# A change to a kernel

A Trainium2 kernel in raw Bass. Each change is traced through the code before it is run; then its result is given, and at the end why.

## The inputs

From the reference program:

~~~python
kernel_name = 'mk_conv_seq_d2_conv_nchw256_r2_4aa511'
~~~

The reference program's inputs, by name, type and shape:

~~~text
x: float32 [4, 128, 32, 32]
L0_conv_g_w: float32 [64, 128]
L0_conv_g_b: float32 [64]
L0_conv_theta_w: float32 [64, 128]
L0_conv_theta_b: float32 [64]
L0_conv_phi_w: float32 [64, 128]
L0_conv_phi_b: float32 [64]
L0_conv_out_w: float32 [128, 64]
L0_conv_out_b: float32 [128]
L1_conv_theta_w: float32 [128, 128]
L1_conv_theta_b: float32 [128]
L1_conv_phi_w: float32 [128, 128]
L1_conv_phi_b: float32 [128]
L1_conv_conv1_w: float32 [128, 128]
L1_conv_conv1_b: float32 [128]
~~~

## The kernel

This version passes the check below. Parts that the changes do not touch are left out, as marked.

~~~python
from contextlib import ExitStack
import concourse.bass as bass
from concourse import mybir
F32 = mybir.dt.float32
F32R = mybir.dt.float32r
BF16 = mybir.dt.bfloat16
ALU = mybir.AluOpType
ACT = mybir.ActivationFunctionType
AX = mybir.AxisListType
IMAGES = 4
C = 128
CI = 64
PIX = 1024
TILE = 128
TILES = PIX // TILE
BANK = 512
GROUPS = PIX // BANK
GT = TILES // GROUPS
PIECES = 4
CHUNKS_PER_PIECE = TILES // PIECES
# ... lines 21 to 32 stand in the diff
            return ctx.enter_context(nc.sbuf_tensor(name, shape, dt))
        def sem(name):
            return ctx.enter_context(nc.semaphore(name))
        pg_w = sb("pg_w", [C, C])
        w = sb("w", [C, W_COLS])
        wi = sb("wi", [CI, I_COLS])
        pg_b = sb("pg_b", [C, C])
        phi_w = sb("phi_w", [C, C])
        phi_b = sb("phi_b", [C, 1])
        T_w_hi, T_w_lo = sb("T_w_hi", [C, C], F32R), sb("T_w_lo", [C, C], F32R)
# ... lines 43 to 49 stand in the diff
        pgT = sb("pgT", [C, TILES, C])
        MT = sb("MT", [CI, C])
        R = sb("R", [CI, C])
        AT = sb("AT", [C, C])
        AT_hi, AT_lo = sb("AT_hi", [C, C], F32R), sb("AT_lo", [C, C], F32R)
        d = sb("d", [C, 1])
        Z = sb("Z", [C, PIX])
        Z_hi, Z_lo = sb("Z_hi", [C, PIX], F32R), sb("Z_lo", [C, PIX], F32R)
        Zres = sb("Zres", [C, PIX])
        T_hi, T_lo = sb("T_hi", [C, PIX], F32R), sb("T_lo", [C, PIX], F32R)
        Phi_hi, Phi_lo = sb("Phi_hi", [C, PIX], F32R), sb("Phi_lo", [C, PIX], F32R)
        V_hi, V_lo = sb("V_hi", [C, TILES * C], F32R), sb("V_lo", [C, TILES * C], F32R)
        negmax = sb("negmax", [C, TILES])
        den = sb("den", [C, TILES])
        rden = sb("rden", [C, TILES])
        P = sb("P", [C, 2, PIX])
        PT_hi = sb("PT_hi", [C, GROUPS, TILES, BANK], F32R)
        PT_lo = sb("PT_lo", [C, GROUPS, TILES, BANK], F32R)
        attended = sb("attended", [C, GROUPS, BANK])
        result = sb("result", [C, GROUPS, BANK])
        ring = ctx.enter_context(nc.psum_tensor("ring", [C, 2, PIX], F32))
# ... lines 71 to 76 stand in the diff
            sem(n + "_loaded") for n in ("pg_w", "pg_b", "wi", "w"))
        first_loaded = [sem(f"first_loaded{h}") for h in range(HALVES)]
        x_loaded = sem("x_loaded")
        idle_ready = sem("idle_ready")
        identity_ready, pad_ready, table_ready = sem("identity_ready"), sem("pad_ready"), sem("table_ready")
        phi_w_ready, w_hi, w_lo = sem("phi_w_ready"), sem("w_hi"), sem("w_lo")
        pg_ready, pg_copied = sem("pg_ready"), sem("pg_copied")
        m_ready, m_copied = sem("m_ready"), sem("m_copied")
        r_ready, r_copied = sem("r_ready"), sem("r_copied")
        a_ready, a_copied = sem("a_ready"), sem("a_copied")
        x_hi, x_lo, a_lo, z_hi, z_lo = (sem(n) for n in ("x_hi", "x_lo", "a_lo", "z_hi", "z_lo"))
# ... lines 88 to 100 stand in the diff
        def half_chunks(h):
# ... lines 102 to 112 stand in the diff
                sp.dma_start(X_first[:, columns(h)], x[0, :, columns(h)]).then_inc(first_loaded[h], 16)
            sp.dma_start(wi[:, :], inner).then_inc(wi_loaded, 16)
            sp.dma_start(X[:, :], x[1]).then_inc(x_loaded, 16)
            def load(b):
                sp.wait_ge(z_ready, b)
                sp.dma_start(X[:, :], x[b]).then_inc(x_loaded, 16)
            def store(b):
                for g in range(GROUPS):
                    sp.wait_ge(result_ready, b * GROUPS + g + 1)
                    sp.dma_start(out[b, :, columns(g)], result[:, g, :]).then_inc(stored[g], 16)
            with sp.Fori(0, IMAGES - 2) as b:
# ... lines 124 to 132 stand in the diff
                for j in chunks:
                    mm = nc.tensor.matmul(to[:, j * C:(j + 1) * C], source[:, j * TILE:(j + 1) * TILE],
                                          pg_w[:, :], start=True, stop=True)
                return mm
            def phi_g(b):
                pe.wait_ge(x_loaded, b * 16)
                phi_g_chunks(ring[:, PG_SLOT, :], X, range(TILES)).then_inc(pg_ready, 1)
            def inner_chunks(chunks):
                for j in chunks:
                    mm = nc.tensor.matmul(ring[0:CI, M_SLOT, 0:CI], pgT[:, j, CI:C], pgT[:, j, 0:CI],
                                          start=(j == 0), stop=(j == TILES - 1))
                return mm
            def inner_product(b):
                pe.wait_ge(pg_copied, b + 1)
                inner_chunks(range(TILES)).then_inc(m_ready, 1)
            def out_times_inner(b):
                pe.wait_ge(m_copied, b + 1)
                nc.tensor.matmul(small[:, 0:C], MT[:, :], wi[:, I_O:I_O + C],
                                 start=True, stop=True).then_inc(r_ready, 1)
            def fold(b):
                pe.wait_ge(r_copied, b + 1)
                nc.tensor.matmul(small[:, 0:C], wi[:, I_T:I_T + C], R[:, :], start=True, stop=False)
                nc.tensor.matmul(small[:, 0:C], identity[:, :], identity[:, :], start=False, stop=True)
                nc.tensor.matmul(small[:, C:C + 1], R[:, :], wi[:, I_TB:I_TB + 1],
                                 start=True, stop=True).then_inc(a_ready, 1)
            def conv_half(slot, weight, source, h, done):
                nc.tensor.matmul(ring[:, slot, columns(h)], weight, source[:, columns(h)],
                                 start=True, stop=True).then_inc(done, 1)
            def three_passes(slot, lefts, rights, done):
                (left_hi, left_lo), (right_hi, right_lo) = lefts, rights
                for n, (left, right) in enumerate(((left_hi, right_hi), (left_hi, right_lo), (left_lo, right_hi))):
                    for h in range(GROUPS):
                        mm = nc.tensor.matmul(ring[:, slot, columns(h)], left, right[:, columns(h)],
                                              start=(n == 0), stop=(n == 2))
                mm.then_inc(done, 1)
            def values(b):
                pe.wait_ge(probs_ready, b * TILES + 4)
                for j in range(TILES):
# ... lines 171 to 176 stand in the diff
            def turn(b, t, h, first=False):
                if h == 0:
                    pe.wait_ge(probs_normed, b * TILES + t + 1)
                if not first:
                    pe.wait_ge(turned_lo, (b * TILES + t - 1) * HALVES + h + 1)
                for j in half_range(h):
# ... lines 183 to 198 stand in the diff
                    for n, (left, right) in enumerate(((V_hi, PT_hi), (V_hi, PT_lo), (V_lo, PT_hi))):
                        mm = nc.tensor.matmul(numer[:, :], left[:, chunk], right[:, g, j, :],
                                              start=(j == 0 and n == 0), stop=(j == TILES - 1 and n == 2))
# ... lines 202 to 208 stand in the diff
                phi_g_chunks(ring[:, PG_SLOT, :], X_first, half_range(h)).then_inc(half["pg"] if h == 0 else pg_ready, 1)
            for h in range(HALVES):
                pe.wait_ge(half["pg_copied"] if h == 0 else pg_copied, 1)
                mm = inner_chunks(half_range(h))
            mm.then_inc(m_ready, 1)
            pe.wait_ge(x_loaded, 16)
            phi_g_chunks(turned, X, range(0, 2))
            pe.wait_ge(pad_ready, 1)
# ... lines 217 to 223 stand in the diff
            for h in range(HALVES):
                conv_half(AX_SLOT, AT[:, :], X_first, h, half["ax"])
            pe.wait_ge(phi_w_ready, 2)
            pe.wait_ge(half["z"], 1)
            conv_half(T_SLOT, w[:, W_T:W_T + C], Z, 0, half["t"])
            pe.wait_ge(z_ready, 1)
# ... lines 230 to 270 stand in the diff
                    out_times_inner(b + 1)
                scores(4)
                turn(b, 3, 0)
                values(b)
                turn(b, 3, 1)
                if has_next:
                    fold(b + 1)
# ... lines 278 to 290 stand in the diff
                attend(b, 0, 1)
                turn(b, 5, 1)
                if has_next:
                    pe.wait_ge(z_ready, b + 2)
                else:
                    pe.wait_ge(v_lo, b + 1)
# ... lines 297 to 318 stand in the diff
            act.dma_start(pg_b[:, :], pg_bias.broadcast_to([C, C])).then_inc(pg_b_loaded, 16)
            act.dma_start(w[:, :], weights).then_inc(w_loaded, 16)
            act.wait_ge(table_ready, 1)
            nc.scalar.activation(table[:, :], table[:, :], ACT.Exp)
            def copy_m(b):
                act.wait_ge(m_ready, b + 1)
                nc.scalar.activation(MT[:, 0:CI], ring[0:CI, M_SLOT, 0:CI], ACT.Copy,
                                     scale=1.0 / PIX).then_inc(m_copied, 1)
            def copy_r(b):
                act.wait_ge(r_ready, b + 1)
                nc.scalar.activation(R[:, :], small[0:CI, 0:C], ACT.Copy).then_inc(r_copied, 1)
            def copy_a(b, to):
                act.wait_ge(a_ready, b + 1)
                nc.scalar.activation(d[:, :], small[:, C:C + 1], ACT.Identity, bias=w[:, B_O:B_O + 1])
                nc.scalar.activation(to[:, :], small[:, 0:C], ACT.Copy).then_inc(a_copied, 1)
            def high_x(b, first):
                act.wait_ge(x_loaded, b * 16)
                if not first:
                    act.wait_ge(ax_ready, b - 1)
                nc.scalar.activation(X_hi[:, :], X[:, :], ACT.Copy).then_inc(x_hi, 1)
            def make_z(b, first):
                act.wait_ge(zres_ready, b * GROUPS)
                act.wait_ge(v_ready, b)
                if not first:
                    act.wait_ge(z_lo, b - 1)
                act.wait_ge(ax_ready, b)
                nc.scalar.activation(Z[:, :], ring[:, AX_SLOT, :], ACT.Identity, bias=d[:, :]).then_inc(z_ready, 1)
            def high_z(b, first):
                act.wait_ge(z_ready, b + 1)
                if not first:
                    act.wait_ge(phi_ready, b - 1)
                nc.scalar.activation(Z_hi[:, :], Z[:, :], ACT.Copy).then_inc(z_hi, 1)
            def high(hi, slot, bias, cols, done):
                nc.scalar.activation(hi[:, cols], ring[:, slot, cols], ACT.Identity, bias=bias).then_inc(done, 1)
            def high_t(b):
                act.wait_ge(t_ready, b)
                act.wait_ge(scores_ready, b * TILES)
                high(T_hi, T_SLOT, w[:, B_T:B_T + 1], slice(0, PIX), t_hi)
            def high_phi(b):
                act.wait_ge(phi_ready, b)
                high(Phi_hi, PHI_SLOT, phi_b[:, :], slice(0, PIX), phi_hi)
            def high_v(b, has_prev):
                if has_prev:
                    act.wait_ge(pieces_done, b * PIECES * GROUPS)
                act.wait_ge(v_ready, b + 1)
                nc.scalar.activation(V_hi[:, :], ring[:, V_SLOT, :], ACT.Copy).then_inc(v_hi, 1)
            def exps(b, t, has_prev):
                if t >= 2 or has_prev:
                    act.wait_ge(turned_ready, (b * TILES + t - 1) * HALVES)
                act.wait_ge(max_ready, b * TILES + t + 1)
                nc.scalar.activation(P[:, t % 2, :], ring[:, S_SLOT[t], :], ACT.Exp, bias=negmax[:, t:t + 1],
                                     accum_out=den[:, t:t + 1]).then_inc(probs_ready, 1)
            def high_turned(b, t, h, has_prev=False):
                g, k = divmod(t, GT)
                if has_prev and k == 0 and h == 0:
                    act.wait_ge(pieces_done, (b - 1) * PIECES * GROUPS + (g + 1) * PIECES)
                act.wait_ge(turned_ready, (b * TILES + t) * HALVES + h + 1)
                nc.scalar.activation(PT_hi[:, g, half_chunks(h), k * TILE:(k + 1) * TILE],
                                     turned[:, columns(h)].rearrange("p (j r) -> p j r", j=CHUNKS_PER_HALF),
                                     ACT.Copy).then_inc(turned_hi, 1)
            def copy_numer(b, g):
                act.wait_ge(pieces_done, (b * GROUPS + g + 1) * PIECES)
                act.wait_ge(zres_ready, b * GROUPS + g + 1)
                nc.scalar.activation(attended[:, g, :], numer[:, :], ACT.Copy).then_inc(numer_copied, 1)
            def high_t_half(h):
                act.wait_ge(half["t"], h + 1)
                high(T_hi, T_SLOT, w[:, B_T:B_T + 1], columns(h), half["t_hi"])
            def high_phi_half(h):
                act.wait_ge(half["phi"], h + 1)
                high(Phi_hi, PHI_SLOT, phi_b[:, :], columns(h), half["phi_hi"])
            act.wait_ge(w_loaded, 16)
            nc.scalar.activation(T_w_hi[:, :], w[:, W_T:W_T + C], ACT.Copy).then_inc(w_hi, 1)
# ... lines 391 to 417 stand in the diff
                    if t == 2:
# ... lines 419 to 436 stand in the diff
        def _(dve):
            nc.vector.memset(idle[:, :], 0.0).then_inc(idle_ready, 1)
            nc.vector.memset(table[:, :], 0.0).then_inc(table_ready, 1)
            def copy_pg_chunks(source, chunks, count, done):
                nc.vector.tensor_tensor(pgT[:, chunks, :], source.rearrange("p (j c) -> p j c", j=count),
                                        pg_b[:, :].rearrange("p (a c) -> p a c", a=1).broadcast_to([C, count, C]),
                                        ALU.add).then_inc(done, 1)
            def copy_pg(b):
                dve.wait_ge(pg_ready, b + 1)
                copy_pg_chunks(ring[:, PG_SLOT, :], slice(0, TILES), TILES, pg_copied)
            def low_a(b):
                dve.wait_ge(a_copied, b + 1)
                nc.vector.tensor_tensor(AT_lo[:, :], small[:, 0:C], AT_hi[:, :].bitcast(F32),
                                        ALU.subtract).then_inc(a_lo, 1)
            def low(lo, hi, slot, bias, cols, done):
                nc.vector.scalar_tensor_tensor(out=lo[:, cols], in0=ring[:, slot, cols], scalar=bias,
                                               in1=hi[:, cols].bitcast(F32), op0=ALU.add,
                                               op1=ALU.subtract).then_inc(done, 1)
            def low_t(b):
                dve.wait_ge(t_hi, b)
                low(T_lo, T_hi, T_SLOT, w[:, B_T:B_T + 1], slice(0, PIX), t_lo)
            def low_phi(b):
                dve.wait_ge(phi_hi, b)
                low(Phi_lo, Phi_hi, PHI_SLOT, phi_b[:, :], slice(0, PIX), phi_lo)
            def low_v(b):
                dve.wait_ge(v_hi, b + 1)
                nc.vector.tensor_tensor(V_lo[:, :], ring[:, V_SLOT, :], V_hi[:, :].bitcast(F32),
                                        ALU.subtract).then_inc(v_lo, 1)
            def row_max(b, t):
                dve.wait_ge(scores_ready, b * TILES + t + 1)
                nc.vector.tensor_reduce(negmax[:, t:t + 1], ring[:, S_SLOT[t], :], AX.X, ALU.max,
                                        negate=True).then_inc(max_ready, 1)
            def norm(b, t):
                dve.wait_ge(probs_ready, b * TILES + t + 1)
                nc.vector.reciprocal(rden[:, t:t + 1], den[:, t:t + 1]).then_inc(rden_ready, 1)
                dve.wait_ge(rden_ready, b * TILES + t + 1)
                nc.vector.tensor_scalar(P[:, t % 2, :], P[:, t % 2, :], rden[:, t:t + 1], None,
                                        ALU.mult).then_inc(probs_normed, 1)
            def low_turned(b, t, h):
                g, k = divmod(t, GT)
                rows = slice(k * TILE, (k + 1) * TILE)
                dve.wait_ge(turned_hi, (b * TILES + t) * HALVES + h + 1)
                nc.vector.tensor_tensor(PT_lo[:, g, half_chunks(h), rows],
# ... lines 480 to 489 stand in the diff
                low(T_lo, T_hi, T_SLOT, w[:, B_T:B_T + 1], columns(h), t_lo if h else half["t_lo"])
            def low_phi_half(h):
                dve.wait_ge(half["phi_hi"], h + 1)
                low(Phi_lo, Phi_hi, PHI_SLOT, phi_b[:, :], columns(h), phi_lo if h else half["phi_lo"])
            dve.wait_ge(pg_b_loaded, 16)
            for h in range(HALVES):
                dve.wait_ge(half["pg"] if h == 0 else pg_ready, 1)
# ... lines 497 to 524 stand in the diff
                    norm(b, t)
                    if t == 4:
                        low_v(b)
                    if t == 7 and has_next:
                        low_t(b + 1)
                    low_turned(b, t - 1, 1)
                    if not has_next:
                        continue
                    if t == 4:
# ... lines 534 to 544 stand in the diff
            nc.gpsimd.memset(identity[:, :], 0.0).then_inc(identity_ready, 1)
            pool.wait_ge(identity_ready, 1)
            nc.gpsimd.affine_select(out=identity[:, :], in_=identity[:, :], compare_op=ALU.not_equal, fill=1.0,
                                    base=0, pattern=[[-1, C]], channel_multiplier=1).then_inc(identity_ready, 1)
            def residual(b, g):
                nc.gpsimd.tensor_tensor(Zres[:, columns(g)], Z[:, columns(g)],
                                        w[:, B_C:B_C + 1].broadcast_to([C, BANK]), ALU.add).then_inc(zres_ready, 1)
            def low_x(b):
                pool.wait_ge(x_hi, b)
                nc.gpsimd.tensor_tensor(X_lo[:, :], X[:, :], X_hi[:, :].bitcast(F32),
                                        ALU.subtract).then_inc(x_lo, 1)
            def low_z(b):
                pool.wait_ge(z_hi, b)
                nc.gpsimd.tensor_tensor(Z_lo[:, :], Z[:, :], Z_hi[:, :].bitcast(F32),
                                        ALU.subtract).then_inc(z_lo, 1)
# ... lines 560 to 566 left out
            nc.gpsimd.tensor_tensor(T_w_lo[:, :], w[:, W_T:W_T + C], T_w_hi[:, :].bitcast(F32),
                                    ALU.subtract).then_inc(w_lo, 1)
            nc.gpsimd.tensor_tensor(phi_w_lo[:, :], phi_w[:, :], phi_w_hi[:, :].bitcast(F32),
                                    ALU.subtract).then_inc(w_lo, 1)
            pool.wait_ge(z_ready, 1)
            for g in range(GROUPS):
# ... lines 573 to 575 left out
            def finish(b, g):
                pool.wait_ge(numer_copied, b * GROUPS + g + 1)
                nc.gpsimd.tensor_tensor(result[:, g, :], attended[:, g, :], Zres[:, columns(g)],
                                        ALU.add).then_inc(result_ready, 1)
            def image(b, has_next):
                for g in range(GROUPS):
                    finish(b - 1, g)
                    pool.wait_ge(stored[g], b * 16)
                    residual(b, g)
                    if g == 0 and has_next:
                        low_x(b + 1)
                if has_next:
                    low_z(b + 1)
# ... lines 589 to 615 left out
~~~

## The check

Each version is built for the chip and then run in the instruction-level simulator with its race detector on. The run must end, and the outputs must be finite and agree with the reference within bounds. A version can fail by a data race, a semaphore race, a deadlock, NaN or inf, wrong values, a read of memory that it has not written, or a refusal by the build. The simulator fills memory that was never written with NaN and refuses most reads of bytes that still belong to an earlier tile.

## Change 1, to the kernel above

~~~diff
--- before.py
+++ after.py
@@ -21,12 +21,14 @@
 HALVES = PIX // BANK
 CHUNKS_PER_HALF = TILES // HALVES
 PIECES_PER_HALF = PIECES // HALVES
+LAST_COLS = BANK - TILE
+LAST_EARLY = 5
 W_T, W_P, W_C = 0, C, 2 * C
 B_T, B_P, B_C, B_O = 3 * C, 3 * C + 1, 3 * C + 2, 3 * C + 3
 W_COLS = 3 * C + 4
 I_T, I_O, I_TB = 0, C, 2 * C
 I_COLS = 2 * C + 1
-WARM_UP = 7
+WARM_UP = 28
 def build(nc, x, pg_weights, pg_bias, inner, weights, out):
     with ExitStack() as ctx:
         def sb(name, shape, dt=F32):
@@ -43,7 +45,7 @@
         phi_w_hi, phi_w_lo = sb("phi_w_hi", [C, C], F32R), sb("phi_w_lo", [C, C], F32R)
         identity = sb("identity", [C, C])
         table = sb("table", [C, 1])
-        idle = sb("idle", [C, BANK], BF16)
+        idle = sb("idle", [C, C], BF16)
         X_first = sb("X_first", [C, PIX])
         X = sb("X", [C, PIX])
         X_hi, X_lo = sb("X_hi", [C, PIX], F32R), sb("X_lo", [C, PIX], F32R)
@@ -71,6 +73,8 @@
         turned = ctx.enter_context(nc.psum_tensor("turned", [C, PIX], F32))
         numer = ctx.enter_context(nc.psum_tensor("numer", [C, BANK], F32))
         small = ctx.enter_context(nc.psum_tensor("small", [C, BANK], F32))
+        last_rows = small[:, 0:LAST_COLS]
+        last_tile = ring[:, 0, 0:TILE]
         S_SLOT = [1, 0, 1, 1, 0, 0, 0, 1]
         PG_SLOT, M_SLOT, V_SLOT, AX_SLOT, T_SLOT, PHI_SLOT = 0, 0, 1, 1, 0, 1
         pg_w_loaded, pg_b_loaded, wi_loaded, w_loaded = (
@@ -88,13 +92,14 @@
         ax_ready, t_ready, t_hi, phi_ready, phi_hi = (
             sem(n) for n in ("ax_ready", "t_ready", "t_hi", "phi_ready", "phi_hi"))
         z_ready, zres_ready, t_lo, phi_lo = sem("z_ready"), sem("zres_ready"), sem("t_lo"), sem("phi_lo")
-        half = {n: sem("half_" + n) for n in ("pg", "pg_copied", "ax", "z", "t", "t_hi", "t_lo", "phi", "phi_hi", "phi_lo")}
+        half = {n: sem("half_" + n) for n in ("pg", "pg_copied", "next_pg", "next_copied", "ax", "z", "t", "t_hi", "t_lo", "phi", "phi_hi", "phi_lo")}
         v_ready, v_hi, v_lo = sem("v_ready"), sem("v_hi"), sem("v_lo")
         scores_ready, max_ready, probs_ready = sem("scores_ready"), sem("max_ready"), sem("probs_ready")
         rden_ready, probs_normed = sem("rden_ready"), sem("probs_normed")
         turned_ready, turned_hi, turned_lo = sem("turned_ready"), sem("turned_hi"), sem("turned_lo")
         pieces_done, numer_copied, result_ready = sem("pieces_done"), sem("numer_copied"), sem("result_ready")
         stored = [sem(f"stored{g}") for g in range(GROUPS)]
+        last_stored = sem("last_stored")
         block = ctx.enter_context(nc.Block())
         def columns(h):
             return slice(h * BANK, (h + 1) * BANK)
@@ -102,11 +107,11 @@
             return slice(h * CHUNKS_PER_HALF, (h + 1) * CHUNKS_PER_HALF)
         def half_range(h):
             return range(h * CHUNKS_PER_HALF, (h + 1) * CHUNKS_PER_HALF)
-        def over_images(eng, image):
-            image(0, False, True)
+        def over_images(eng, first_image, image):
+            first_image()
             with eng.Fori(1, IMAGES - 1) as b:
-                image(b, True, True)
-            image(IMAGES - 1, True, False)
+                image(b, True)
+            image(IMAGES - 1, False)
         @block.sync
         def _(sp):
             for h in range(HALVES):
@@ -124,9 +129,14 @@
                 load(b + 2)
                 store(b)
             store(IMAGES - 2)
-            store(IMAGES - 1)
+            parts = ((0, slice(0, BANK)), (1, slice(0, LAST_COLS)), (1, slice(LAST_COLS, BANK)))
+            for n, (g, cols) in enumerate(parts):
+                sp.wait_ge(result_ready, (IMAGES - 1) * GROUPS + n + 1)
+                sp.dma_start(out[IMAGES - 1, :, g * BANK + cols.start:g * BANK + cols.stop],
+                             result[:, g, cols]).then_inc(last_stored, 16)
             for g in range(GROUPS):
-                sp.wait_ge(stored[g], 16 * IMAGES)
+                sp.wait_ge(stored[g], 16 * (IMAGES - 1))
+            sp.wait_ge(last_stored, 16 * len(parts))
         @block.tensor
         def _(pe):
             def phi_g_chunks(to, source, chunks):
@@ -171,6 +181,25 @@
                     mm = nc.tensor.matmul(ring[:, V_SLOT, j * C:(j + 1) * C], Z[:, j * TILE:(j + 1) * TILE],
                                           w[:, W_C:W_C + C], start=True, stop=True)
                 mm.then_inc(v_ready, 1)
+            def fold_x(b):
+                pe.wait_ge(x_lo, b)
+                pe.wait_ge(a_lo, b)
+                pe.wait_ge(v_lo, b)
+                three_passes(AX_SLOT, (AT_hi[:, :], AT_lo[:, :]), (X_hi, X_lo), ax_ready)
+            def theta(b):
+                pe.wait_ge(w_lo, 2)
+                pe.wait_ge(z_lo, b)
+                pe.wait_ge(probs_ready, (b - 1) * TILES + 7)
+                three_passes(T_SLOT, (T_w_hi[:, :], T_w_lo[:, :]), (Z_hi, Z_lo), t_ready)
+            def phi(b):
+                pe.wait_ge(probs_ready, b * TILES)
+                three_passes(PHI_SLOT, (phi_w_hi[:, :], phi_w_lo[:, :]), (Z_hi, Z_lo), phi_ready)
+            def scores_half(t, h):
+                rows = slice(t * TILE, (t + 1) * TILE)
+                for n, (left, right) in enumerate(((T_hi, Phi_hi), (T_hi, Phi_lo), (T_lo, Phi_hi))):
+                    mm = nc.tensor.matmul(ring[:, S_SLOT[t], columns(h)], left[:, rows], right[:, columns(h)],
+                                          start=(n == 0), stop=(n == 2))
+                return mm
             def scores(t):
                 rows = slice(t * TILE, (t + 1) * TILE)
                 three_passes(S_SLOT[t], (T_hi[:, rows], T_lo[:, rows]), (Phi_hi, Phi_lo), scores_ready)
@@ -183,16 +212,23 @@
                     mm = nc.tensor.transpose(turned[:, j * TILE:(j + 1) * TILE],
                                              P[:, t % 2, j * TILE:(j + 1) * TILE], identity[:, :])
                 mm.then_inc(turned_ready, 1)
-            def attend(b, g, i, first=False, last=False):
+            def turn_tile(b, t, first=False):
+                for h in range(HALVES):
+                    turn(b, t, h, first)
+            def attend_last(to, rows, j):
+                chunk = slice(j * C, (j + 1) * C)
+                for n, (left, right) in enumerate(((V_hi, PT_hi), (V_hi, PT_lo), (V_lo, PT_hi))):
+                    mm = nc.tensor.matmul(to, left[:, chunk], right[:, GROUPS - 1, j, rows],
+                                          start=(j == 0 and n == 0), stop=(j == TILES - 1 and n == 2))
+                return mm
+            def attend(b, g, i, first=False):
                 if i % PIECES_PER_HALF == 0:
                     h = i // PIECES_PER_HALF
                     pe.wait_ge(turned_lo, (b * TILES + (g + 1) * GT - 1) * HALVES + h + 1)
                 if i == 0:
                     if g == 0:
                         pe.wait_ge(v_lo, b + 1)
-                    if last:
-                        pe.wait_ge(result_ready, b * GROUPS + g)
-                    elif not first:
+                    if not first:
                         pe.wait_ge(numer_copied, b * GROUPS + g)
                 for j in range(i * CHUNKS_PER_PIECE, (i + 1) * CHUNKS_PER_PIECE):
                     chunk = slice(j * C, (j + 1) * C)
@@ -202,7 +238,7 @@
                 mm.then_inc(pieces_done, 1)
             pe.wait_ge(idle_ready, 1)
             for _ in range(WARM_UP):
-                nc.tensor.matmul(small[:, :], idle[:, 0:C], idle[:, :], start=True, stop=True)
+                nc.tensor.matmul(small[:, 0:C], idle[:, :], idle[:, :], start=True, stop=True)
             pe.wait_ge(pg_w_loaded, 16)
             for h in range(HALVES):
                 pe.wait_ge(first_loaded[h], 16)
@@ -217,7 +253,7 @@
             pe.wait_ge(identity_ready, 2)
             pe.wait_ge(wi_loaded, 16)
             out_times_inner(0)
-            phi_g_chunks(turned, X, range(2, 4))
+            phi_g_chunks(turned, X, range(2, 4)).then_inc(half["next_pg"], 1)
             fold(0)
             phi_g_chunks(turned, X, range(4, TILES)).then_inc(pg_ready, 1)
             pe.wait_ge(a_copied, 1)
@@ -230,41 +266,73 @@
             conv_half(PHI_SLOT, phi_w[:, :], Z, 0, half["phi"])
             conv_half(PHI_SLOT, phi_w[:, :], Z, 1, half["phi"])
             conv_half(T_SLOT, w[:, W_T:W_T + C], Z, 1, half["t"])
-            def image(b, has_prev, has_next):
-                if has_prev:
-                    pe.wait_ge(t_lo, b + 1)
-                    if has_next:
-                        phi_g(b + 1)
-                else:
+            def first_image():
+                for h in range(HALVES):
+                    pe.wait_ge(half["phi_lo"] if h == 0 else phi_lo, 1)
                     pe.wait_ge(half["t_lo"], 1)
+                    mm = scores_half(0, h)
+                mm.then_inc(scores_ready, 1)
+                pe.wait_ge(t_lo, 1)
+                scores(1)
+                pe.wait_ge(probs_ready, 1)
+                scores(2)
+                pe.wait_ge(pg_copied, 2)
+                turn_tile(0, 0, first=True)
+                pe.wait_ge(probs_ready, 2)
+                inner_product(1)
+                pe.wait_ge(probs_ready, 3)
+                scores(3)
+                turn_tile(0, 1)
+                pe.wait_ge(a_copied, 1)
+                out_times_inner(1)
+                scores(4)
+                turn_tile(0, 2)
+                values(0)
+                fold(1)
+                pe.wait_ge(probs_ready, 5)
+                scores(5)
+                turn_tile(0, 3)
+                fold_x(1)
+                pe.wait_ge(probs_ready, 6)
+                scores(6)
+                turn(0, 4, 0)
+                attend(0, 0, 0, first=True)
+                turn(0, 4, 1)
+                pe.wait_ge(z_ready, 2)
+                scores(7)
+                turn(0, 5, 0)
+                attend(0, 0, 1)
+                turn(0, 5, 1)
+                theta(1)
+                turn(0, 6, 0)
+                attend(0, 0, 2)
+                turn(0, 6, 1)
+                phi(1)
+                attend(0, 0, 3)
+            def image(b, has_next):
+                pe.wait_ge(t_lo, b + 1)
+                if has_next:
+                    phi_g(b + 1)
                 pe.wait_ge(phi_lo, b + 1)
                 scores(0)
-                if has_prev:
-                    for h in range(HALVES):
-                        turn(b - 1, 7, h)
-                else:
-                    pe.wait_ge(t_lo, 1)
+                turn_tile(b - 1, 7)
                 if has_next:
                     pe.wait_ge(pg_copied, b + 2)
                 scores(1)
-                if has_prev:
-                    attend(b - 1, 1, 0)
-                turn(b, 0, 0, first=not has_prev)
-                if has_prev:
-                    attend(b - 1, 1, 1)
-                turn(b, 0, 1, first=not has_prev)
+                attend(b - 1, 1, 0)
+                turn(b, 0, 0)
+                attend(b - 1, 1, 1)
+                turn(b, 0, 1)
                 scores(2)
                 turn(b, 1, 0)
-                if has_prev:
-                    attend(b - 1, 1, 2)
+                attend(b - 1, 1, 2)
                 turn(b, 1, 1)
                 if has_next:
                     inner_product(b + 1)
                 pe.wait_ge(probs_ready, b * TILES + 3)
                 scores(3)
                 turn(b, 2, 0)
-                if has_prev:
-                    attend(b - 1, 1, 3)
+                attend(b - 1, 1, 3)
                 turn(b, 2, 1)
                 if has_next:
                     pe.wait_ge(a_copied, b + 1)
@@ -278,13 +346,10 @@
                 pe.wait_ge(probs_ready, b * TILES + 5)
                 scores(5)
                 turn(b, 4, 0)
-                attend(b, 0, 0, first=not has_prev)
+                attend(b, 0, 0)
                 turn(b, 4, 1)
                 if has_next:
-                    pe.wait_ge(x_lo, b + 1)
-                    pe.wait_ge(a_lo, b + 1)
-                    pe.wait_ge(v_lo, b + 1)
-                    three_passes(AX_SLOT, (AT_hi[:, :], AT_lo[:, :]), (X_hi, X_lo), ax_ready)
+                    fold_x(b + 1)
                 pe.wait_ge(probs_ready, b * TILES + 6)
                 scores(6)
                 turn(b, 5, 0)
@@ -297,22 +362,26 @@
                 scores(7)
                 turn(b, 6, 0)
                 if has_next:
-                    pe.wait_ge(w_lo, 2)
-                    pe.wait_ge(z_lo, b + 1)
-                    pe.wait_ge(probs_ready, b * TILES + 7)
-                    three_passes(T_SLOT, (T_w_hi[:, :], T_w_lo[:, :]), (Z_hi, Z_lo), t_ready)
+                    theta(b + 1)
                 attend(b, 0, 2)
                 turn(b, 6, 1)
                 if has_next:
-                    pe.wait_ge(probs_ready, b * TILES + 8)
-                    three_passes(PHI_SLOT, (phi_w_hi[:, :], phi_w_lo[:, :]), (Z_hi, Z_lo), phi_ready)
+                    phi(b + 1)
                 attend(b, 0, 3)
-            over_images(pe, image)
-            last = IMAGES - 1
-            for h in range(HALVES):
-                turn(last, 7, h)
-            for i in range(PIECES):
-                attend(IMAGES - 1, 1, i, last=True)
+            over_images(pe, first_image, image)
+            pe.wait_ge(turned_lo, (IMAGES * TILES - 1) * HALVES)
+            for j in range(LAST_EARLY):
+                attend_last(last_rows, slice(0, LAST_COLS), j)
+            for h in range(HALVES):
+                turn(IMAGES - 1, 7, h)
+            for j in range(LAST_EARLY, TILES):
+                mm = attend_last(last_rows, slice(0, LAST_COLS), j)
+            mm.then_inc(pieces_done, 1)
+            for h in range(HALVES):
+                pe.wait_ge(turned_lo, (IMAGES * TILES - 1) * HALVES + h + 1)
+                for j in half_range(h):
+                    mm = attend_last(last_tile, slice(LAST_COLS, BANK), j)
+            mm.then_inc(pieces_done, 1)
         @block.scalar
         def _(act):
             act.dma_start(pg_w[:, :], pg_weights).then_inc(pg_w_loaded, 16)
@@ -391,27 +460,48 @@
             copy_m(0)
             copy_r(0)
             copy_a(0, AT)
+            high_x(1, first=True)
             act.wait_ge(phi_w_ready, 2)
             nc.scalar.activation(phi_w_hi[:, :], phi_w[:, :], ACT.Copy).then_inc(w_hi, 1)
             high_t_half(0)
             high_phi_half(0)
             high_phi_half(1)
             high_t_half(1)
-            def image(b, has_prev, has_next):
-                if has_prev:
-                    high_turned(b - 1, 7, 0)
-                exps(b, 0, has_prev)
-                if has_prev:
-                    high_turned(b - 1, 7, 1)
+            def first_image():
+                exps(0, 0, False)
                 for t in range(1, TILES):
-                    high_turned(b, t - 1, 0, has_prev)
-                    exps(b, t, has_prev)
+                    exps(0, t, False)
+                    if t == 2:
+                        copy_m(1)
+                    if t == 3:
+                        copy_r(1)
                     if t == 4:
-                        high_v(b, has_prev)
+                        high_v(0, False)
+                    high_turned(0, t - 1, 0)
+                    if t == 7:
+                        high_t(1)
+                    high_turned(0, t - 1, 1)
+                    if t == 4:
+                        copy_a(1, AT_hi)
+                    if t == 5:
+                        make_z(1, first=True)
+                        high_z(1, first=True)
+                    if t == 7:
+                        high_phi(1)
+                copy_numer(0, 0)
+            def image(b, has_next):
+                high_turned(b - 1, 7, 0)
+                exps(b, 0, True)
+                high_turned(b - 1, 7, 1)
+                for t in range(1, TILES):
+                    high_turned(b, t - 1, 0, True)
+                    exps(b, t, True)
+                    if t == 4:
+                        high_v(b, True)
                     if t == 7 and has_next:
                         high_t(b + 1)
                     high_turned(b, t - 1, 1)
-                    if t == 3 and has_prev:
+                    if t == 3:
                         copy_numer(b - 1, 1)
                     if not has_next:
                         continue
@@ -419,18 +509,18 @@
                         copy_m(b + 1)
                     if t == 3:
                         copy_r(b + 1)
-                        high_x(b + 1, first=not has_prev)
+                        high_x(b + 1, first=False)
                     if t == 4:
                         act.wait_ge(z_ready, b + 1)
                         copy_a(b + 1, AT_hi)
                     if t == 5:
-                        make_z(b + 1, first=not has_prev)
-                        high_z(b + 1, first=not has_prev)
+                        make_z(b + 1, first=False)
+                        high_z(b + 1, first=False)
                     if t == 7:
                         high_phi(b + 1)
                 if has_next:
                     copy_numer(b, 0)
-            over_images(act, image)
+            over_images(act, first_image, image)
             for h in range(HALVES):
                 high_turned(IMAGES - 1, 7, h)
         @block.vector
@@ -480,10 +570,10 @@
                                         turned[:, columns(h)].rearrange("p (j r) -> p j r", j=CHUNKS_PER_HALF),
                                         PT_hi[:, g, half_chunks(h), rows].bitcast(F32),
                                         ALU.subtract).then_inc(turned_lo, 1)
-            def finish_last(g):
-                dve.wait_ge(pieces_done, ((IMAGES - 1) * GROUPS + g + 1) * PIECES)
+            def finish_last_group(source, g, cols, count):
+                dve.wait_ge(pieces_done, (IMAGES - 1) * GROUPS * PIECES + count)
                 dve.wait_ge(zres_ready, IMAGES * GROUPS)
-                nc.vector.tensor_tensor(result[:, g, :], numer[:, :], Zres[:, columns(g)],
+                nc.vector.tensor_tensor(result[:, g, cols], source, Zres[:, g * BANK + cols.start:g * BANK + cols.stop],
                                         ALU.add).then_inc(result_ready, 1)
             def low_t_half(h):
                 dve.wait_ge(half["t_hi"], h + 1)
@@ -497,28 +587,42 @@
                 copy_pg_chunks(ring[:, PG_SLOT, columns(h)], half_chunks(h), CHUNKS_PER_HALF,
                                half["pg_copied"] if h == 0 else pg_copied)
             dve.wait_ge(m_ready, 1)
-            dve.wait_ge(pg_ready, 2)
-            copy_pg_chunks(turned[:, :], slice(0, TILES), TILES, pg_copied)
+            dve.wait_ge(half["next_pg"], 1)
+            copy_pg_chunks(turned[:, columns(0)], half_chunks(0), CHUNKS_PER_HALF, half["next_copied"])
             dve.wait_ge(a_copied, 1)
             for h in range(HALVES):
                 dve.wait_ge(half["ax"], h + 1)
                 nc.vector.tensor_scalar(Z[:, columns(h)], ring[:, AX_SLOT, columns(h)], d[:, :], None,
                                         ALU.add).then_inc(z_ready if h else half["z"], 1)
+            dve.wait_ge(pg_ready, 2)
+            copy_pg_chunks(turned[:, columns(1)], half_chunks(1), CHUNKS_PER_HALF, pg_copied)
             low_t_half(0)
             low_phi_half(0)
             low_phi_half(1)
-            def image(b, has_prev, has_next):
-                if has_prev:
-                    if has_next:
-                        copy_pg(b + 1)
-                if not has_prev:
-                    low_t_half(1)
+            low_t_half(1)
+            def first_image():
+                row_max(0, 0)
+                for t in range(TILES):
+                    if t < TILES - 1:
+                        row_max(0, t + 1)
+                    norm(0, t)
+                    if t >= 1:
+                        low_turned(0, t - 1, 0)
+                    if t == 7:
+                        low_t(1)
+                    if t >= 1:
+                        low_turned(0, t - 1, 1)
+                    if t == 4:
+                        low_v(0)
+                        low_a(1)
+                low_phi(1)
+            def image(b, has_next):
+                if has_next:
+                    copy_pg(b + 1)
                 row_max(b, 0)
-                if has_prev:
-                    low_turned(b - 1, 7, 0)
+                low_turned(b - 1, 7, 0)
                 norm(b, 0)
-                if has_prev:
-                    low_turned(b - 1, 7, 1)
+                low_turned(b - 1, 7, 1)
                 for t in range(1, TILES):
                     row_max(b, t)
                     low_turned(b, t - 1, 0)
@@ -534,11 +638,12 @@
                         low_a(b + 1)
                     if t == 7:
                         low_phi(b + 1)
-            over_images(dve, image)
+            over_images(dve, first_image, image)
+            finish_last_group(numer[:, :], 0, slice(0, BANK), PIECES)
             low_turned(IMAGES - 1, 7, 0)
             low_turned(IMAGES - 1, 7, 1)
-            for g in range(GROUPS):
-                finish_last(g)
+            finish_last_group(last_rows, 1, slice(0, LAST_COLS), PIECES + 1)
+            finish_last_group(last_tile, 1, slice(LAST_COLS, BANK), PIECES + 2)
         @block.gpsimd
         def _(pool):
             nc.gpsimd.memset(MT[:, CI:C], 0.0).then_inc(pad_ready, 1)
~~~

### Trace

1. Hunks in order.
 - Constants LAST_COLS=384, LAST_EARLY=5, WARM_UP=28; `idle` becomes [128,128].
 - Views `last_rows` (bank `small`, columns 0:384) and `last_tile` (ring slot 0, columns 0:128).
 - Semaphores next_pg, next_copied, last_stored.
 - `over_images` takes a separate `first_image`.
 - SP stores the last image in three parts.
 - PE: helpers fold_x, theta, phi, scores_half, turn_tile, attend_last; warm-up; next_pg increment; a new first image; a new tail.
 - ACT: high_x(1) moves to the preamble; new first_image.
 - DVE: the `turned` copy is split in halves; low_t_half(1) moves up; new first_image; three finish calls.

2. Preamble. `phi_g_chunks(turned, X, range(2, 4)).then_inc(half["next_pg"], 1)`: chunks 0..3 fill columns 0:512, one bank; chunks 4..7 fill the other. DVE reads half 0 after next_pg while PE may write half 1, so the two touch different banks, which the Trainium skill's PSUM page says is clean. pgT chunks 0..3 are overwritten after `dve.wait_ge(m_ready, 1)`, so image 0's inner product is done. The second copy waits `pg_ready, 2` and raises pg_copied to 2. Nobody waits on next_copied: does pg_copied>=2 cover half 0? Both copies sit on DVE, whose queue the Trainium skill calls strict FIFO; the later increment covers both. The Z tensor_scalar ops between them need PE's ax halves, issued after pg_ready 2, so no cycle.

3. ACT high_x(1) waits x_loaded 16, before any second load: load(2) needs z_ready 2. Pool's `low_x` waits x_hi 1. The exact pool lines 573-575 are left out and unchanged; an earlier x_hi cannot block them.

4. PE first image, start. scores_half(0,0) writes slot 1 bank 0 after half phi_lo 1 and half t_lo 1; T rows 0:128 and Phi columns 0:512 are ready. h=1 waits phi_lo 1. ACT and DVE may still read slot 1's other bank during h=0: a different bank. scores(1) writes slot 0 after t_lo 1, the last T read. scores(2) writes slot 1 after probs_ready 1.

5. Middle of the first image, slots [1,0,1,1,0,0,0,1].
 - turn_tile(0,0) overwrites `turned` after pg_copied 2.
 - inner_product(1) writes slot 0 after probs_ready 2, when exps(1) has read it.
 - scores(3), slot 1, after probs_ready 3.
 - out_times_inner(1) waits m_copied 2, so scores(4) over slot 0 follows copy_m.
 - values(0), slot 1, waits probs_ready 4.
 - fold(1) waits r_copied 2, after copy_r read `small`.
 - scores(5) after probs 5; scores(6) after probs 6; both slot 0.
 - fold_x(1), slot 1, after v_lo 1.
 - scores(7), slot 1, after z_ready 2, when make_z has read AX.
 - theta(1): probs_ready (1-1)*8+7=7. phi(1): probs_ready 8.
 Each overwrite has its wait.

6. Is there a cycle? ACT t=2: exps(2) needs turned_ready 2 and max_ready 3; DVE runs row_max(2) at t=1, and PE issued scores(2) before turn 0. copy_m(1) needs m_ready 2, issued before scores(3). t=3: exps(3) needs turned_ready 4, given by turn_tile(0,1), which precedes out_times_inner(1); copy_r(1) follows. t=4: exps(4) needs 6, from turn_tile(0,2); high_v needs values(0), issued next; high_turned(3) needs turn 3, which waits r_copied 2 (in fold(1), met by copy_r(1) at t=3), probs 5, norm(3) and turned_lo 6. DVE t=4 does row_max(5), norm(4), low_turned(3), low_v, low_a; copy_a(1) follows high_turned(3,1), and fold(1) is already issued. t=5: high_turned(4,*) needs turn 4, which precedes PE's z_ready 2 wait; attend piece 0 between them needs turned_lo 7, met by tile 3. make_z then frees scores(7); DVE's row_max(7) at t=6 waits for it. t=7: turn(6,0) follows theta(1); high_t(1) needs t_ready 1 and scores_ready 8; high_phi(1) needs phi(1). No cycle.

7. A removed wait: image 0's `act.wait_ge(z_ready, b + 1)` before copy_a guarded `d`, which DVE reads to make Z. Can copy_a(1) overwrite d early? ACT already passed `half["t"]` 2 in high_t_half(1), and PE issued that matmul after `pe.wait_ge(z_ready, 1)`. Ordered through PE. AT_hi has no earlier reader.

8. P reuse: exps(t) waits turned_ready (t-1)*2, so tile t-2 has been transposed. In image 1, exps(1,0) waits 14, tile 6. turn_tile(0,7) waits probs_normed 8 and turned_lo 13, 14. Image 1: t_lo 2 and phi_lo 2 follow low_t(1) and low_phi(1); pg_copied 3 matches copy_pg(2). numer_copied 1 comes from copy_numer(0,0) before attend(0,1,0). pieces_done after first_image is 4, then 8 per image.

9. Tail, early part. After image 3, pieces_done is 4+24=28, the count of finish g=0 (24+4). PE waits turned_lo 31*2=62: tile 6 complete, so rows 0:384 (tiles 4,5,6) are written. attend_last into `small`: its last readers copy_a(3) and low_a(3) were waited for through a_lo 3 in fold_x(3). start falls at j=0 only; the turns between go to another PSUM tensor, so the sums survive. ACT and DVE write tile 7 in columns 384:512, disjoint from the reads.

10. Tail, last tile. last_tile's slot 0 bank last held scores(6); turn(3,7,0) waited probs_normed 32, hence exps(6) is done. Its halves wait turned_lo 63 and 64, all from low_turned(3,7). pieces_done becomes 29 then 30, matching PIECES+1 and PIECES+2. While DVE reads `small`, PE writes ring: different banks. DVE's first finish precedes low_turned(3,7) but needs only 28 and zres_ready 8, neither behind it.

11. result_ready: can DVE's increments mix with pool's? zres_ready 8 follows pool's finish(2,1) and `stored[g], 48`, so pool's six are counted and result has been stored before DVE writes. SP waits 7, 8, 9. Three DMAs share last_stored, but the only wait is the full 48; stored[g] ends at 48=16*3. Output columns 0:512, 512:896, 896:1024 cover the image.

12. Legality: N=384 and N=128 fit one bank; each DVE finish has one PSUM input; the warm-up reads a memset tile. SBUF shrinks, and three semaphores are added.

13. The riskiest new access is copy_a(1) writing d without its wait, closed by `pe.wait_ge(z_ready, 1)` ahead of the T half that ACT waited for; next is last_tile over slot 0, closed by probs_normed 32. No fault was found, so a pass is forecast.

Verdict before the run: it passes the check (chance of passing: 85 in 100).

### Result

The version passed the check.

## Why change 1 passed

A near version failed with a data race:

~~~text
RaceCondition: Single-core race (core 0)
WRITE(PT_hi) without proper synchronization with prior op READ(PT_hi) which is PE instruction #811, but this WRITE is only synchronized with PE instructions through #792.
Prior Instruction I-962 :  PE Matmult out=[dt.float32@small_set:[[512, 128], [1, 384]]] in=[dt.float32r@PT_hi_set+4096:[[8192, 128], [1, 384]], dt.float32r@V_lo_set:[[1024, 128], [1, 128]]] start_tensor_calc=False stop_tensor_calc=False tile_size=(128, 128) tile_position=(0, 0) 
[cut]
~~~

From that version to this one:

~~~diff
--- before.py
+++ after.py
@@ -370,4 +370,5 @@
                 attend(b, 0, 3)
             over_images(pe, first_image, image)
+            pe.wait_ge(turned_lo, (IMAGES * TILES - 1) * HALVES)
             for j in range(LAST_EARLY):
                 attend_last(last_rows, slice(0, LAST_COLS), j)
~~~

The risky place is the tail of PE. `attend_last` for `range(LAST_EARLY)` reads `PT_hi` and `PT_lo`, group 1, columns 0:384, before `turn(IMAGES - 1, 7, h)`, and `attend_last` holds no wait. Those columns are tiles 4, 5 and 6. Before the tail, PE's highest wait on `turned_lo` is 60, in `turn(3, 6, 1)`, which covers tile 5 only. `pe.wait_ge(turned_lo, (IMAGES * TILES - 1) * HALVES)` raises it to 62, both halves of tile 6. DVE's `low_turned` waits `turned_hi` first, so 62 covers ACT's writes to `PT_hi` as well.

The near version lacks exactly this line. Its message names a PE read of `PT_hi_set+4096`, 384 wide, against `V_lo`: group 1, chunk 0, third pass. The write is likely `high_turned(3, 6, 0)`, which waits only `turned_ready` 61. From the last transpose of `turn(3, 6, 0)`, the printed PE order gives 6 matmuls, 4 transposes, 6 matmuls and 3 matmuls: 19, the distance from #792 to #811.

The deciding rule comes from the code and the message: a wait must cover the newest tile in the slice read. The Trainium skill agrees that engines run in parallel and are ordered only by semaphores. The chip was not run.

The trace in hindsight. Step 9 decided it: "PE waits turned_lo 31*2=62: tile 6 complete" closes the read that the near version left open. The recount agrees: 28, 29 and 30 for `pieces_done`, 63 and 64 for the last halves, 7 to 9 for `result_ready`. Step 13 ranked the write to `d` as riskiest, while the near run shows that the early reads depend on the wait of step 9. Step 3 rested partly on left-out pool lines. Step 2 inferred from VectorE's order that the later increment covers the earlier copy; the simulator accepted this, and the chip is not run.

To carry over. When part of an accumulation is moved ahead of the calls that carried its waits, compute the newest tile inside the slice now read and check that a wait already passed on the reading engine reaches that tile's last write.
